# A change to a kernel

A Trainium2 kernel in raw Bass. Each change is traced through the code before it is run; then its result is given, and at the end why.

## The inputs

From the reference program:

~~~python
kernel_name = 'mk_decoder_preln_d4_seqx_r8_54ed21'
~~~

The reference program's inputs, by name, type and shape:

~~~text
x: float32 [4, 256, 256]
ctx_2048: float32 [4, 256, 256]
L0_attn_Wq: float32 [256, 512]
L0_attn_Wk: float32 [256, 256]
L0_attn_Wv: float32 [256, 256]
L0_attn_Wo: float32 [512, 256]
L0_ffn_up_kernel: float32 [256, 1024]
L0_ffn_up_bias: float32 [1024]
L0_ffn_down_kernel: float32 [1024, 256]
L0_ffn_down_bias: float32 [256]
L1_attn_ln1_g: float32 [256]
L1_attn_ln1_b: float32 [256]
L1_attn_ln2_g: float32 [256]
L1_attn_ln2_b: float32 [256]
L1_attn_tm_w: float32 [256]
L1_attn_tm_u: float32 [256]
L1_attn_tm_mu_r: float32 [256]
L1_attn_tm_mu_k: float32 [256]
L1_attn_tm_mu_v: float32 [256]
L1_attn_tm_Wr: float32 [256, 256]
L1_attn_tm_Wk: float32 [256, 256]
L1_attn_tm_Wv: float32 [256, 256]
L1_attn_tm_Wout: float32 [256, 256]
L1_attn_cm_mu_r: float32 [256]
L1_attn_cm_mu_k: float32 [256]
L1_attn_cm_Wr: float32 [256, 256]
L1_attn_cm_Wk: float32 [256, 256]
L1_attn_cm_Wv: float32 [256, 256]
L1_xattn_gamma: float32 []
L1_ffn_down_w: float32 [256, 128]
L1_ffn_down_b: float32 [128]
L1_ffn_up_w: float32 [128, 256]
L1_ffn_up_b: float32 [256]
L1_ffn_router_w: float32 [256, 8]
L1_ffn_router_b: float32 [8]
L1_ffn_shared_w1: float32 [128, 128]
L1_ffn_shared_b1: float32 [128]
L1_ffn_shared_w2: float32 [128, 128]
L1_ffn_shared_b2: float32 [128]
L1_ffn_core_w: float32 [256, 256]
L1_ffn_core_b: float32 [256]
L1_ffn_e0_w1: float32 [128, 128]
L1_ffn_e0_b1: float32 [128]
L1_ffn_e0_w2: float32 [128, 128]
L1_ffn_e0_b2: float32 [128]
L1_ffn_e1_w1: float32 [128, 256]
L1_ffn_e1_b1: float32 [256]
L1_ffn_e1_w2: float32 [256, 128]
L1_ffn_e1_b2: float32 [128]
L1_ffn_e2_w1: float32 [128, 384]
L1_ffn_e2_b1: float32 [384]
L1_ffn_e2_w2: float32 [384, 128]
L1_ffn_e2_b2: float32 [128]
L1_ffn_e3_w1: float32 [128, 512]
L1_ffn_e3_b1: float32 [512]
L1_ffn_e3_w2: float32 [512, 128]
L1_ffn_e3_b2: float32 [128]
L1_ffn_e4_w1: float32 [128, 128]
L1_ffn_e4_b1: float32 [128]
L1_ffn_e4_w2: float32 [128, 128]
L1_ffn_e4_b2: float32 [128]
L1_ffn_e5_w1: float32 [128, 256]
L1_ffn_e5_b1: float32 [256]
L1_ffn_e5_w2: float32 [256, 128]
L1_ffn_e5_b2: float32 [128]
L1_ffn_e6_w1: float32 [128, 384]
L1_ffn_e6_b1: float32 [384]
L1_ffn_e6_w2: float32 [384, 128]
L1_ffn_e6_b2: float32 [128]
L1_ffn_e7_w1: float32 [128, 512]
L1_ffn_e7_b1: float32 [512]
L1_ffn_e7_w2: float32 [512, 128]
L1_ffn_e7_b2: float32 [128]
L2_attn_wq: float32 [256, 256]
L2_attn_wk: float32 [256, 64]
L2_attn_wv: float32 [256, 64]
L2_attn_wo: float32 [256, 256]
L2_ffn_router_w: float32 [16, 256]
L2_ffn_w_gate: float32 [16, 256, 176]
L2_ffn_w_up: float32 [16, 256, 176]
L2_ffn_w_down: float32 [16, 176, 256]
L2_ffn_sh_gate: float32 [256, 704]
L2_ffn_sh_up: float32 [256, 704]
L2_ffn_sh_down: float32 [704, 256]
L2_ffn_sh_gate_w: float32 [256, 1]
L3_attn_wq: float32 [256, 256]
L3_attn_wk: float32 [256, 64]
L3_attn_wv: float32 [256, 64]
L3_attn_wo: float32 [256, 256]
L3_xattn_w: float32 [256]
L3_xattn_u: float32 [256]
L3_ffn_W_up: float32 [1024, 256]
L3_ffn_W_gate: float32 [1024, 256]
L3_ffn_W_down: float32 [256, 1024]
~~~

## The kernel

This version passes the check below. Parts that the changes do not touch are left out, as marked.

~~~python
from contextlib import ExitStack
import numpy as np
import concourse.bass as bass
from concourse import mybir
F32 = mybir.dt.float32
BF16 = mybir.dt.bfloat16
U32 = mybir.dt.uint32
ALU = mybir.AluOpType
ACT = mybir.ActivationFunctionType
AX = mybir.AxisListType.X
P = 128
B, T, D = 4, 256, 256
TT = B * T // P
KD = D // P
CH = 512
NCH = B * T // CH
TPC = CH // P
# ... lines 18 to 31 left out
B_SIZES = {"down": KD * P, "up": D, "router": KD * E1, "sh1": P, "sh2": P, "core": KD * D,
# ... lines 33 to 40 left out
R_SIZES = {"b_dn0": D, "b_up1": D, "b_core": D, "b_router": E1, "gamma": 1}
# ... lines 42 to 96 left out
def build_decoder(nc, x, ctx, wa, wb, wl, w2f, vec, rowv, const, out):
    es = ExitStack()
    def sb(name, shape, dt=F32):
        return es.enter_context(nc.sbuf_tensor(name, shape, dt))
    def sem(name):
        return es.enter_context(nc.semaphore(name))
    X = sb("X", [P, TT, D])
    H = sb("H", [P, TT, D])
    HT = sb("HT", [P, KD, B * T])
    CX = sb("CX", [P, TT, D])
    CXT = sb("CXT", [P, KD, B * T])
# ... lines 108 to 114 left out
    WB = wb_store.enter_context(nc.sbuf_tensor("WB", [P, B_N], F32))
    PS = es.enter_context(nc.psum_tensor("PS", [P, 8, 512], F32))
    gate_rows = nc.dram_tensor("gate_rows", [E2 + 1, B * T], F32, kind="Internal").ap()
    q_parts, k_parts = (nc.dram_tensor(x, [3, D, B * T], BF16, kind="Internal").ap() for x in ("q_parts", "k_parts"))
    xq_parts, xk_parts = (nc.dram_tensor(x, [3, TT * P, D], BF16, kind="Internal").ap() for x in ("xq_parts", "xk_parts"))
# ... lines 120 to 127 left out
    rv = lambda name: part(ROW, R_AT, name)
    cst = lambda name, k=None: part(CST, C_AT, name, k)
    ident = cst("ident")
    def tok(a):
        return a.rearrange("b (h p) d -> p (b h) d", p=P)
    names = ["x_in0", "x_in1", "ctx_in", "const_in", "a_in", "b_in", "late_in", "ctx_turned", "ctx_copied", "masks_made",
             "stats", "moments", "std", "rstd", "normed", "turned", "turned_out",
             "q_staged", "k_staged", "v_staged", "scores", "row_max", "bias", "exps", "turn_a", "turn_b",
             "copied_a", "copied_b", "pv", "den_inv", "heads_out", "head_tmp", "masked",
             "proj", "proj_rot", "rot_free", "rope_cos", "rope_sin", "rope_sum", "v_proj", "v_out", "o_proj", "x_added",
             "up_ps", "act_out", "down_ps", "gate_ps", "mult_out", "dve_chain", "pool_chain", "act_chain", "pe_mark",
             "dve_mark", "act_mark", "pool_mark", "bias_in", "gates", "gates_sent", "gates_back",
             "part_h", "rest", "part_m", "part_l", "parts_out", "stacked0", "stacked1", "stacked2", "stacked3",
             "out_done"] + [f"w_slot{j}" for j in range(RING2)] + [f"g_slot{j}" for j in range(RINGG)]
    S = {n: sem(n) for n in names}
    done = dict.fromkeys(names, 0)
    def link(eng, ins, name):
        done[name] += 1
        ins.then_inc(S[name], 1)
        eng.wait_ge(S[name], done[name])
    def load_all():
        with nc.Block() as block:
            @block.sync
            def _(sp):
                half = TT // 2
# ... lines 153 to 163 left out
    def turn_context():
        with nc.Block() as block:
# ... lines 166 to 179 left out
            def _(act):
                for g in range(TT // 2):
                    act.wait_ge(S["ctx_turned"], g + 1)
                    act.activation(CXT[:, :, g * 256:(g + 1) * 256],
                                   PS[:, g, :].rearrange("p (k n) -> p k n", k=KD), ACT.Copy)
    def layernorm(src, dst, dstT=None, gain=None, shift=None, first=False, rows=None, pre=None, split=None):
        with ExitStack() as st:
            tag = str(nc.next_id())
            stats = st.enter_context(nc.sbuf_tensor("stats" + tag, [P, TT, 6], F32))
            mom = st.enter_context(nc.sbuf_tensor("mom" + tag, [P, TT, 2], F32))
            std = st.enter_context(nc.sbuf_tensor("std" + tag, [P, TT], F32))
            rstd = st.enter_context(nc.sbuf_tensor("rstd" + tag, [P, TT], F32))
# ... lines 192 to 194 left out
            with nc.Block() as block:
                @block.vector
                def _(dve):
                    def measure(g):
# ... lines 199 to 204 left out
                        for t in (2 * g, 2 * g + 1):
                            dve.bn_stats(stats[:, t, :], src[:, t, :]).then_inc(S["stats"], 1)
# ... lines 207 to 209 left out
                    def apply(g):
# ... lines 211 to 213 left out
                        for t in (2 * g, 2 * g + 1):
                            dve.tensor_scalar(dst[:, t, :], src[:, t, :], mom[:, t, 0:1], rstd[:, t:t + 1],
                                              ALU.subtract, ALU.mult).then_inc(S["normed"], 1)
# ... lines 217 to 222 left out
                def _(act):
# ... lines 224 to 229 left out
                    def copy(g):
                        act.wait_ge(S["turned"], d["turned"] + g + 1)
                        src_ps = PS[:, tbank(g), :].rearrange("p (k n) -> p k n", k=KD)
                        if gain is None:
                            act.activation(dstT(slice(0, KD), g), src_ps, ACT.Copy)
# ... lines 235 to 238 left out
                    def high(g):
                        act.wait_ge(S["normed"], d["normed"] + 2 * g + 2)
                        act.activation(split[0][:, g, 0], dst[:, 2 * g:2 * g + 2, :], ACT.Copy).then_inc(S["part_h"], 1)
                    def middle(g):
                        act.wait_ge(S["rest"], d["rest"] + g + 1)
                        act.activation(split[0][:, g, 1], split[1][:, g], ACT.Copy).then_inc(S["part_m"], 1)
                    for g in range(NG + 2):
                        if g < NG:
                            root(g)
                        if split is not None and 1 <= g <= NG:
                            high(g - 1)
                        if split is not None and g >= 2:
# ... lines 251 to 253 left out
                if split is not None:
                    @block.gpsimd
                    def _(pool):
                        def low(g):
                            pool.wait_ge(S["part_m"], d["part_m"] + g + 1)
                            pool.tensor_tensor(split[0][:, g, 2], split[1][:, g], split[0][:, g, 1], ALU.subtract
                                               ).then_inc(S["part_l"], 1)
                        for g in range(NG + 1):
                            if g < NG:
                                pool.wait_ge(S["part_h"], d["part_h"] + g + 1)
                                pool.tensor_tensor(split[1][:, g], dst[:, 2 * g:2 * g + 2, :], split[0][:, g, 0], ALU.subtract
                                                   ).then_inc(S["rest"], 1)
# ... lines 266 to 268 left out
                    def _(sp):
                        for g in range(NG):
                            split[2](sp, g, d)
                if dstT is not None or rows is not None:
                    @block.tensor
                    def _(pe):
                        def product(g):
                            lhs, rhs, nk = rows
                            for t in (2 * g, 2 * g + 1):
                                for k in range(nk):
                                    last = pe.matmul(PS[:, t, 0:D], lhs(k, t), rhs(k), start=k == 0, stop=k == nk - 1)
                                last.then_inc(S["o_proj"], 1)
                        def turn(g):
# ... lines 282 to 284 left out
                            for k in range(KD):
                                for j in range(2):
                                    last = pe.transpose(PS[:, tbank(g), k * 256 + j * P:k * 256 + (j + 1) * P],
                                                        dst[:, 2 * g + j, k * P:(k + 1) * P], ident)
# ... lines 289 to 294 left out
            for n, k in (("stats", TT), ("moments", TT), ("std", NG), ("rstd", NG), ("normed", TT),
                         ("turned", NG if dstT is not None else 0), ("o_proj", TT if rows is not None else 0),
                         *((n, NG if split is not None else 0) for n in ("part_h", "rest", "part_m", "part_l"))):
                done[n] += k
    def add_product(dst):
        def pre(dve, g):
            v = dst[:, 2 * g:2 * g + 2, :]
            link(dve, dve.tensor_tensor(v, v, PS[:, 2 * g:2 * g + 2, 0:D], ALU.add), "dve_chain")
# ... lines 303 to 311 left out
    def attention(hd, units, causal, scale, q_of, k_of, v_of, out_of, softcap=None, gamma=None,
# ... lines 313 to 318 left out
        with ExitStack() as st:
            def tmp(name, shape, dt=F32):
                return st.enter_context(nc.sbuf_tensor(name + tag, shape, dt))
# ... lines 322 to 325 left out
            PR = tmp("PR", [P, 2, 2, 512])
            PT = tmp("PT", [P, 2, 2, 512])
# ... lines 328 to 345 left out
            def batches(eng, body):
                body(0, False, True)
                with eng.Fori(1, B - 1) as bb:
                    body(bb, False)
                body(B - 1, True)
            with nc.Block() as block:
# ... lines 352 to 386 left out
                def _(pe):
# ... lines 388 to 428 left out
                    def product(bb, i):
# ... lines 430 to 438 left out
                        for n in range(2):
                            for what in range(2):
                                for h in range(2):
# ... lines 442 to 444 left out
                                    src = PT[:, i % 2, h, T:width] if n else PT[:, i % 2, h, 0:T]
                                    lhs = VM[:, u % 2, n, quad, 32 * s:32 * s + 32] if what == 0 else cols[:, quad, :]
                                    last = pe.matmul(bank[at:at + 32, what * T + lo:what * T + T], lhs, src,
# ... lines 448 to 466 left out
                def _(dve):
# ... lines 468 to 494 left out
                    def normalise(bb, u):
# ... lines 496 to 500 left out
                        dst, add = out_of(bb, u)
                        to = dst if add is None else OU[:, u % 2, :]
                        for lo in (0, P // 2):
                            hi = P // 2 - lo
                            ins = dve.tensor_tensor(to[lo:lo + P // 2], bank[lo:lo + P // 2, 0:T],
                                                    DI[hi:hi + P // 2, u % 2, :], ALU.mult)
                        ins.then_inc(S["heads_out"], 1)
                        if add is not None:
                            dve.wait_ge(S["heads_out"], U + (3 + d["heads_out"]))
                            dve.scalar_tensor_tensor(dst, OU[:, u % 2, :], 1.0 if gamma is None else gamma, dst,
# ... lines 511 to 527 left out
                def _(act):
                    act.nop().then_inc(S["copied_b"], 1)
                    act.nop().then_inc(S["exps"], 2)
                    def exps(bb, i):
# ... lines 532 to 534 left out
                        if softcap is not None:
                            act.wait_ge(S["scores"], G + (1 + 2 * npair + d["scores"]))
                            for m in range(2):
                                n = P * (m + 1) if causal else T
                                v = PR[:, pr, :, m * T:m * T + n]
                                ins = act.activation(v, PS[:, 2 * pr:2 * pr + 2, m * T:m * T + n], ACT.Tanh, scale=scale / softcap)
                                if m == 1:
                                    ins.then_inc(S["exps"], 1)
                            act.wait_ge(S["exps"], G + (3 + d["exps"]))
                            for m in range(2):
                                n = P * (m + 1) if causal else T
                                v = PR[:, pr, :, m * T:m * T + n]
                                ins = act.activation(v, v, ACT.Exp, scale=softcap)
                            ins.then_inc(S["bias"], 1)
                            return
                        act.wait_ge(S["bias"], G + (1 + d["bias"]))
                        for h in range(2):
                            for m in range(2):
                                n = P * (m + 1) if causal else T
                                ins = act.activation(PR[:, pr, h, m * T:m * T + n], PS[:, 2 * pr + h, m * T:m * T + n],
                                                     ACT.Exp, bias=NB[:, pr, 2 * h + m:2 * h + m + 1], scale=scale)
                        ins.then_inc(S["exps"], 1)
                    def copy(bb, i):
# ... lines 558 to 560 left out
                        act.activation(PT[:, i % 2, 1, 0:width], PS[:, 5, 0:width], ACT.Copy).then_inc(S["copied_b"], 1)
# ... lines 562 to 574 left out
                            ("exps", n + 2), ("turn_a", n), ("turn_b", n + 2), ("copied_a", n + 1),
                            ("copied_b", n + 1), ("pv", n + 2 * npair), ("den_inv", B * units),
                            ("heads_out", B * units + 2), ("masked", n if softcap is not None else 0)):
                done[name] += k
    def project(w, nq, hd, QT, KT, V, arrived=None, split=None, first=None):
        d = dict(done)
        cos = cst(f"cos{hd}", 1)
        sin = cst(f"sin{hd}", 1)
        nchunk = CH // T
        work = [(w["q"], w["qp"], QT, j, c) for j in range(nq) for c in range(NCH)]
        work += [(w["k"], w["kp"], KT, j, c) for j in range(2) for c in range(NCH)]
        if split is not None:
            work = [(a, ap, to, j, c) for c in range(NCH) for (a, ap, to, j, c2) in work if c2 == c]
        NW = len(work) // NCH
        with ExitStack() as st:
            tag = str(nc.next_id())
            if split is not None:
                SPL = st.enter_context(nc.sbuf_tensor("SPL" + tag, [P, NW, 3, CH], BF16))
# ... lines 593 to 598 stand in the diff
                    if arrived is not None:
                        pe.wait_ge(*arrived)
                    for n, (a, ap, _, j, c) in enumerate(work):
                        if n >= 2:
                            pe.wait_ge(S["rope_sin"], d["rope_sin"] + n - 1)
                        for half, wt in enumerate((a, ap)):
                            for k in range(KD):
                                last = pe.matmul(PS[:, 2 * (n % 2) + half, :], wt[:, k, j * P:(j + 1) * P],
                                                 HT[:, k, c * CH:(c + 1) * CH], start=k == 0, stop=k == KD - 1)
                        last.then_inc(S["proj"], 1)
                    for t in range(TT):
                        if t >= 2:
                            pe.wait_ge(S["v_out"], d["v_out"] + t - 1)
                        for k in range(KD):
                            last = pe.matmul(PS[:, 4 + t % 2, 0:D], HT[:, k, t * P:(t + 1) * P], w["v"][:, k, :],
                                             start=k == 0, stop=k == KD - 1)
                        last.then_inc(S["v_proj"], 1)
                @block.vector
                def _(dve):
                    if first is not None:
                        first(dve)
                    for n, (_, _, dst, j, c) in enumerate(work):
                        dve.wait_ge(S["proj"], d["proj"] + n + 1)
                        if split is not None and n >= 2:
                            dve.wait_ge(S["part_l"], d["part_l"] + n - 1)
                        ps = lambda half: PS[:, 2 * (n % 2) + half, :].rearrange("p (b t) -> p b t", t=T)
                        tm = lambda a: a[:, n % 2].rearrange("p (b t) -> p b t", t=T)
                        dve.tensor_tensor(tm(RC), ps(0), cos.to_broadcast([P, nchunk, T]), ALU.mult).then_inc(S["rope_cos"], 1)
                        dve.tensor_tensor(tm(RS), ps(1), sin.to_broadcast([P, nchunk, T]), ALU.mult).then_inc(S["rope_sin"], 1)
                        dve.wait_ge(S["rope_cos"], d["rope_cos"] + n + 1)
                        dve.wait_ge(S["rope_sin"], d["rope_sin"] + n + 1)
                        if split is None:
# ... lines 631 to 666 stand in the diff
        done["v_proj"] += TT
        done["v_out"] += TT
        if split is not None:
            for name in ("rope_sum", "part_h", "rest", "part_m", "part_l"):
                done[name] += len(work)
    def fetch_parts(sp, hd, dst, src, order, name):
        for base in range(2 if hd == 8 else 1):
            for j in range(NSTACK[hd]):
                at = 64 * base + hd * j
                sp.dma_start(dst(base)[at:at + hd], src(order[j], base)).then_inc(S[name], 16)
    def stacked_attention(layer, w, nq, hd, scale, arrived=None):
        QT = HT
        with ExitStack() as s2:
            V = s2.enter_context(nc.sbuf_tensor(f"V{layer}", [P, TT, D], F32))
            r = 32 // hd
            nbase = 2 if hd == 8 else 1
            SQ = s2.enter_context(nc.sbuf_tensor(f"SQ{layer}", [P, D // hd // nbase, B * T], BF16))
            SK = s2.enter_context(nc.sbuf_tensor(f"SK{layer}", [P, nbase, 4, B * T], BF16))
# ... lines 685 to 687 left out
            def fetch(sp, c):
                cs = slice(c * CH, (c + 1) * CH)
                if hd == 8:
                    half = lambda a, which, u: a[which, u * P:(u + 1) * P, cs]
                    q_src = lambda which, u: half(q_parts, which, u).rearrange("(a d) t -> d a t", d=hd)
                    k_src = lambda which, u: half(k_parts, which, u).rearrange("(s r d) t -> d s r t", r=r, d=hd)[:, :, 0]
                else:
                    q_src = lambda which, base: q_parts[which, :, cs].rearrange("(a d) t -> d a t", d=hd)
                    k_src = lambda which, base: k_parts[which, :, cs].rearrange("(a b d) t -> d a b t", a=4, d=hd)[:, :, 0]
                fetch_parts(sp, hd, lambda u: SK[:, u, :, cs], k_src, PARTS_K, f"stacked{c}")
                fetch_parts(sp, hd, lambda u: SQ[:, :, cs], q_src, PARTS_Q, f"stacked{c}")
            NW = nq + 2
            def send(act, SPL, d, n):
                c, j = n // NW, n % NW
                dst, j2 = (q_parts, j) if j < nq else (k_parts, j - nq)
                act.wait_ge(S["part_l"], d["part_l"] + n + 1)
                act.dma_start(dst[:, j2 * P:(j2 + 1) * P, c * CH:(c + 1) * CH].rearrange("a p t -> p a t"), SPL[:, j]
                              ).then_inc(S["parts_out"], 16)
            def split(sp, d):
                sp.wait_ge(S["parts_out"], d["parts_out"] + 16 * NW)
                fetch(sp, 0)
                sp.wait_ge(S["parts_out"], d["parts_out"] + 16 * NW * NCH)
            def zeros(dve):
                dve.memset(SK[64:128, 0], 0.0)
                dve.memset(SK[0:64, 1], 0.0)
            project(w, nq, hd, None, None, V, arrived, (send, split), zeros if hd == 8 else None)
            done["parts_out"] += 16 * NCH * (nq + 2)
            def rest(sp):
                fetch(sp, 1)
            def arrivals(bb):
                c = bb * T // CH if isinstance(bb, int) else 1
                return [(f"stacked{c}", at0[f"stacked{c}"] + NR)]
            per = nq // 2
            def queries(b, u, s, quad, lo, n):
                blk = s * r + quad if hd == 8 else (4 * u + s) * r + quad
                return SQ[0:rows, blk, bass.ds(b * T + lo, n)]
            def keys(b, u, s, quad, lo, n):
                a = SK[0:rows, u, s] if hd == 8 else SK[0:rows, 0, 2 * u + s // 2]
                return a[:, bass.ds(b * T + lo, n)]
            attention(hd, nq, True, scale, q_of=None, k_of=None,
                      v_of=lambda b, u, n: V[:, 2 * b + n, (u // per) * P:(u // per + 1) * P],
                      out_of=lambda b, u: (QT[:, u, bass.ds(b * T, T)], None),
                      stack=(queries, keys, arrivals, rest))
            for c in range(NCH):
                done[f"stacked{c}"] += NR
        return ExitStack(), add_product(X), (lambda k, t: QT[:, k, t * P:(t + 1) * P], lambda k: w["o"][:, k, :], nq)
    def self_attention(layer, w, nq, hd, scale, softcap=None, arrived=None):
        st = ExitStack()
        if True:
            QT = st.enter_context(nc.sbuf_tensor(f"QT{layer}", [P, nq, B * T], F32))
            KT = st.enter_context(nc.sbuf_tensor(f"KT{layer}", [P, 2, B * T], F32))
            V = st.enter_context(nc.sbuf_tensor(f"V{layer}", [P, TT, D], F32))
            project(w, nq, hd, QT, KT, V, arrived)
            per = nq // 2
            attention(hd, nq, True, scale,
                      q_of=lambda b, u: QT[:, u, bass.ds(b * T, T)],
                      k_of=lambda b, u: KT[:, u // per, bass.ds(b * T, T)],
                      v_of=lambda b, u, n: V[:, 2 * b + n, (u // per) * P:(u // per + 1) * P],
                      out_of=lambda b, u: (QT[:, u, bass.ds(b * T, T)], None), softcap=softcap)
        return st, add_product(X), (lambda k, t: QT[:, k, t * P:(t + 1) * P], lambda k: w["o"][:, k, :], nq)
    def stacked_cross(hd, SQ, SK, after):
# ... lines 749 to 751 left out
        head = lambda b, u, s, q, lo, n: bass.ds(((2 * b + u) * 8 + s * r + q) * D + lo, n)
# ... lines 753 to 762 left out
    def quantise_fp4():
# ... lines 764 to 766 left out
        with ExitStack() as st:
            def tmp(name, shape, dt=F32):
                return st.enter_context(nc.sbuf_tensor(name + tag, shape, dt))
# ... lines 770 to 774 left out
            with nc.Block() as block:
                @block.scalar
                def _(act):
# ... lines 778 to 782 left out
                    for g in range(8):
                        act.wait_ge(S["turned"], d["turned"] + g + 1)
                        if g < 4:
                            k, f = g // 2, 4 * (g % 2)
                            dst = wA("up0", KD)[:, k, f * P:(f + 4) * P]
                            act.activation(dst, PS[:, g, :], ACT.Copy)
                        else:
                            f = 2 * (g - 4)
                            act.activation(wA("dn0")[:, f * D:(f + 2) * D], PS[:, g, :], ACT.Copy)
                @block.vector
                def _(dve):
                    L = lambda ins: link(dve, ins, "dve_chain")
# ... lines 795 to 814 left out
                def _(pe):
                    upT, dnT = wA("upT0", 8), wA("dnT0", KD)
                    for g in range(8):
                        pe.wait_ge(S["dve_mark"], d["dve_mark"] + 1 + g // 4)
                        for j in range(4):
                            if g < 4:
                                src = upT[:, 4 * (g % 2) + j, (g // 2) * P:(g // 2 + 1) * P]
                            else:
                                f = 2 * (g - 4) + j // 2
                                src = dnT[:, j % 2, f * P:(f + 1) * P]
                            last = pe.transpose(PS[:, g, j * P:(j + 1) * P], src, ident)
# ... lines 826 to 829 left out
    def mlp(n, up, gate, down, mode, bias=None, scales=None, load=None, gates=None, beside=None):
# ... lines 831 to 833 left out
        with ExitStack() as st:
            def tmp(name, shape, dt=F32):
                return st.enter_context(nc.sbuf_tensor(name + tag, shape, dt))
            AO = tmp("AO", [P, NCH, CH])
            MO = tmp("MO", [P, NCH, CH])
            HO = tmp("HO", [P, NCH, CH])
            with nc.Block() as block:
# ... lines 841 to 845 left out
                def _(pe):
                    def go_up(i, c):
                        if gates is not None and c == 0:
                            pe.wait_ge(S[f"w_slot{i % RING2}"], 16 * (i // RING2 + 1))
                        if i >= 1:
                            name = "mult_out" if two else "act_out"
                            pe.wait_ge(S[name], d[name] + NCH * (i - 1) + c + 1)
                        for half, w in enumerate((up, gate) if two else (up,)):
                            for k in range(KD):
                                last = pe.matmul(PS[:, 2 * c + half, :], w(i, k), HT[:, k, c * CH:(c + 1) * CH],
                                                 start=k == 0, stop=k == KD - 1)
                        last.then_inc(S["up_ps"], 1)
                    def go_down(i, c):
                        src, name = (HO, "pool_mark") if gates is not None else (MO, "mult_out") if two else (AO, "act_out")
                        pe.wait_ge(S[name], d[name] + NCH * i + c + 1)
                        for j in range(TPC):
                            t = c * TPC + j
                            last = pe.matmul(PS[:, 4 + t // 2, (t % 2) * D:(t % 2 + 1) * D], src[:, c, j * P:(j + 1) * P],
# ... lines 864 to 866 left out
                    for c in range(NCH):
                        go_up(0, c)
                    for i in range(n):
                        for c in range(NCH):
# ... lines 871 to 874 left out
                def _(act):
                    for i in range(n):
                        for c in range(NCH):
                            act.wait_ge(S["up_ps"], d["up_ps"] + NCH * i + c + 1)
                            if i >= 1:
                                name = "mult_out" if two else "down_ps"
                                act.wait_ge(S[name], d[name] + NCH * (i - 1) + c + 1)
                            if two:
                                ins = act.activation(AO[:, c], PS[:, 2 * c, :], ACT.Silu,
                                                     scale=1.0 if scales is None else scales[:, 0:1])
                            else:
                                ins = act.activation(AO[:, c], PS[:, 2 * c, :], ACT.Gelu_apprx_tanh, bias=bias[:, i:i + 1])
                            ins.then_inc(S["act_out"], 1)
                if two:
                    @block.vector
                    def _(dve):
                        for i in range(n):
                            for c in range(NCH):
                                dve.wait_ge(S["act_out"], d["act_out"] + NCH * i + c + 1)
                                if i >= 1:
                                    name = "pool_mark" if gates is not None else "down_ps"
                                    dve.wait_ge(S[name], d[name] + NCH * (i - 1) + c + 1)
                                if scales is None:
                                    ins = dve.tensor_tensor(MO[:, c], PS[:, 2 * c + 1, :], AO[:, c], ALU.mult)
                                else:
                                    ins = dve.scalar_tensor_tensor(MO[:, c], PS[:, 2 * c + 1, :], scales[:, 1:2],
                                                                   AO[:, c], ALU.mult, ALU.mult)
                                ins.then_inc(S["mult_out"], 1)
# ... lines 903 to 906 left out
                if bias is not None:
                    @block.gpsimd
                    def _(pool):
                        row = rv("b_dn0").rearrange("p (a n) -> p a n", a=1).to_broadcast([P, TT, D])
                        pool.tensor_tensor(X[:], X[:], row, ALU.add).then_inc(S["pool_mark"], 1)
                if gates is not None:
                    @block.gpsimd
                    def _(pool):
                        for i in range(n):
                            for c in range(NCH):
                                pool.wait_ge(S["mult_out"], d["mult_out"] + NCH * i + c + 1)
                                if c == 0:
                                    pool.wait_ge(S[f"g_slot{i % RINGG}"], 32 * (i // RINGG + 1))
                                if i >= 1:
                                    pool.wait_ge(S["down_ps"], d["down_ps"] + NCH * (i - 1) + c + 1)
                                pool.tensor_tensor(HO[:, c], MO[:, c], gates(i)[:, c * CH:(c + 1) * CH],
                                                   ALU.mult).then_inc(S["pool_mark"], 1)
            for name, k in (("up_ps", NCH * n), ("down_ps", NCH * n), ("act_out", NCH * n),
                            ("mult_out", NCH * n if two else 0),
                            ("pool_mark", NCH * n if gates is not None else 1 if bias is not None else 0)):
                done[name] += k
    def mixing():
        tag = str(nc.next_id())
        st = ExitStack()
        def tmp(name, shape, dt=F32):
            return st.enter_context(nc.sbuf_tensor(name + tag, shape, dt))
        N = tmp("N", [P, TT, D])
# ... lines 934 to 942 left out
        halves = [(j, c) for c in range(NCH) for j in range(KD)]
        NHV = len(halves)
        piece = lambda a, j, c: a[:, j, c * CH:(c + 1) * CH]
# ... lines 946 to 951 left out
        def products(pe, d, n, w, bank, wait=None):
            pe.wait_ge(S["dve_mark"], d["dve_mark"] + KD * (n + 1))
            for m, (j, c) in enumerate(halves):
                if wait is not None:
                    pe.wait_ge(S[wait], d[wait] + m + 1)
                for k in range(KD):
                    last = pe.matmul(PS[:, bank + m, :], w[:, k, j * P:(j + 1) * P],
                                     flat(XM[:, n, k])[:, c * CH:(c + 1) * CH], start=k == 0, stop=k == KD - 1)
# ... lines 960 to 967 left out
        with nc.Block() as block:
            @block.vector
            def _(dve):
                link(dve, dve.tensor_tensor(DF[:], cur, prev, ALU.subtract), "dve_chain")
# ... lines 972 to 997 left out
        with nc.Block() as block:
            @block.vector
            def _(dve):
                link(dve, dve.tensor_tensor(DF[:], cur, prev, ALU.subtract), "dve_chain")
# ... lines 1002 to 1007 left out
            def _(pe):
                products(pe, d, 0, wA("ck", KD), 0)
                pe.wait_ge(S["dve_mark"], d["dve_mark"] + 2 * KD)
                for t in range(TT):
                    for k in range(KD):
                        last = pe.matmul(PS[:, 4 + t // 2, (t % 2) * D:(t % 2 + 1) * D], flat(XM[:, 1, k])[:, t * P:(t + 1) * P],
# ... lines 1014 to 1034 left out
    def route(E, extra, weights, logits_of, gates_of, G, GT):
# ... lines 1036 to 1038 left out
        with ExitStack() as st:
            def tmp(name, shape, dt=F32):
                return st.enter_context(nc.sbuf_tensor(name + tag, shape, dt))
# ... lines 1042 to 1045 left out
            with nc.Block() as block:
# ... lines 1047 to 1068 left out
                def _(dve):
# ... lines 1070 to 1074 left out
                    dve.tensor_tensor(PRB[:], LG[:], wide(r1), ALU.subtract).then_inc(S["dve_mark"], 1)
# ... lines 1076 to 1096 left out
    def experts1():
# ... lines 1098 to 1100 left out
        with ExitStack() as st:
            def tmp(name, shape, dt=F32):
                return st.enter_context(nc.sbuf_tensor(name + tag, shape, dt))
# ... lines 1104 to 1110 left out
            HA = tmp("HA", [P, 4, CH])
            HB = tmp("HB", [P, 4, CH])
# ... lines 1113 to 1118 left out
            def gates_of(dve, L, PRB, RK, LG, r1, r2, wide, d):
                L(dve.tensor_reduce(r2[:], PRB[:], AX, ALU.max))
                dve.tensor_tensor(LG[:], PRB[:], wide(r2), ALU.subtract).then_inc(S["dve_mark"], 1)
# ... lines 1122 to 1129 left out
            work = [(f, c) for f in range(n_all) for c in range(NCH)]
            with nc.Block() as block:
# ... lines 1132 to 1138 left out
                def _(pe):
# ... lines 1140 to 1144 left out
                    def go_up(n):
# ... lines 1146 to 1149 left out
                        pe.matmul(PS[:, n % 2, :], w, GH[:, c * CH:(c + 1) * CH], start=True, stop=True).then_inc(S["up_ps"], 1)
# ... lines 1151 to 1201 left out
                def _(dve):
# ... lines 1203 to 1205 left out
                    for n, (f, c) in enumerate(work):
# ... lines 1207 to 1209 left out
                        if f < NF:
                            ins = dve.scalar_tensor_tensor(HB[:, n % 4, :], HA[:, n % 4, :], gb1[:, f:f + 1],
                                                           GB[:, owner[f], c * CH:(c + 1) * CH], ALU.subtract, ALU.mult)
                        else:
                            ins = dve.tensor_scalar(HB[:, n % 4, :], HA[:, n % 4, :], 0.1, None, ALU.mult)
                        ins.then_inc(S["mult_out"], 1)
# ... lines 1216 to 1219 left out
                    dve.wait_ge(S["down_ps"], d["down_ps"] + len(work))
# ... lines 1221 to 1223 left out
                    for t in range(TT):
                        dve.wait_ge(S["o_proj"], d["o_proj"] + t + 1)
                        dve.tensor_tensor(X[:, t, :], X[:, t, :], PS[:, t % 4, 0:D], ALU.add).then_inc(S["x_added"], 1)
# ... lines 1227 to 1230 left out
    def experts2():
        tag = str(nc.next_id())
        with ExitStack() as st:
            def tmp(name, shape, dt=F32):
                return st.enter_context(nc.sbuf_tensor(name + tag, shape, dt))
# ... lines 1236 to 1249 left out
            def load(sp, d):
                sp.dma_start(gate_rows[:, :], GT[0:E2 + 1, :]).then_inc(S["gates_sent"], 16)
                def weights(i):
                    if i >= RING2:
                        sp.wait_ge(S["down_ps"], d["down_ps"] + NCH * (i - RING2 + 1))
                    sp.dma_start(W2[:, i % RING2, :], w2f[i]).then_inc(S[f"w_slot{i % RING2}"], 16)
                def gates(i):
                    if i >= RINGG:
                        sp.wait_ge(S["pool_mark"], d["pool_mark"] + NCH * (i - RINGG + 1))
# ... lines 1259 to 1273 left out
    def wkv_scan():
# ... lines 1275 to 1277 left out
        with ExitStack() as st:
            def tmp(name, shape, dt=F32):
                return st.enter_context(nc.sbuf_tensor(name + tag, shape, dt))
            O, PN, QN = (tmp(x, [P, NS, T + 1]) for x in ("O", "PN", "QN"))
            A2, E2_, EV, A1 = (tmp(x, [P, NS, T]) for x in ("A2", "E2", "EV", "A1"))
            K = HT[:].rearrange("p k (b t) -> p (k b) t", t=T)
            V = CXT[:].rearrange("p k (b t) -> p (k b) t", t=T)
# ... lines 1285 to 1287 left out
            with nc.Block() as block:
                @block.vector
                def _(dve):
# ... lines 1291 to 1294 left out
                    for s in range(NS):
                        k = s // B
                        ins = dve.tensor_tensor_scan(O[:, s, 1:T + 1], w[:, k:k + 1].to_broadcast([P, T]), K[:, s, :], -1e38,
                                                     ALU.add, ALU.max)
                    L(ins)
                    dve.tensor_tensor(E2_[:], K, new(O), ALU.subtract).then_inc(S["dve_mark"], 1)
                    for k in range(KD):
                        ins = dve.scalar_tensor_tensor(half(A2, k), half(old(O), k), w[:, k:k + 1], half(new(O), k),
                                                       ALU.add, ALU.subtract)
                    ins.then_inc(S["dve_mark"], 1)
# ... lines 1305 to 1307 left out
                    for s in range(NS):
                        dve.tensor_tensor_scan(PN[:, s, 1:T + 1], A2[:, s, :], EV[:, s, :], 0.0, ALU.mult, ALU.add)
                        ins = dve.tensor_tensor_scan(QN[:, s, 1:T + 1], A2[:, s, :], E2_[:, s, :], 0.0, ALU.mult, ALU.add)
                    L(ins)
                    for k in range(KD):
                        ins = dve.scalar_tensor_tensor(half(EV, k), half(K, k), u[:, k:k + 1], half(old(O), k), ALU.add, ALU.max)
                    L(ins)
                    dve.tensor_tensor(A1[:], old(O), EV[:], ALU.subtract).then_inc(S["dve_mark"], 1)
                    for k in range(KD):
                        ins = dve.scalar_tensor_tensor(half(E2_, k), half(K, k), u[:, k:k + 1], half(EV, k), ALU.add, ALU.subtract)
                    ins.then_inc(S["dve_mark"], 1)
# ... lines 1319 to 1348 left out
    def ternary(SC):
        d = dict(done)
        tag = str(nc.next_id())
        with ExitStack() as st:
            def tmp(name, shape, dt=F32):
                return st.enter_context(nc.sbuf_tensor(name + tag, shape, dt))
# ... lines 1355 to 1392 left out
    def cross16(left):
        hd = 16
        NR = 16 * NSTACK[hd]
        with ExitStack() as cs:
# ... lines 1397 to 1403 left out
            with ExitStack() as ss:
                SPL = ss.enter_context(nc.sbuf_tensor("SPLX", [P, TT // 2, 3, 2, D], BF16))
                REST = CX[:].rearrange("p (g t) d -> p g t d", t=2)
                def send(sp, g, d):
                    fetch(sp, g, SK, xk_parts, PARTS_K)
                    sp.wait_ge(S["part_l"], d["part_l"] + g + 1)
                    for t in range(2):
                        sp.dma_start(xq_parts[:, (2 * g + t) * P:(2 * g + t + 1) * P, :].rearrange("a p c -> p a c"),
                                     SPL[:, g, :, t]).then_inc(S["parts_out"], 16)
                    if g == TT // 2 - 1:
                        sp.wait_ge(S["parts_out"], d["parts_out"] + 16 * TT)
# ... lines 1415 to 1419 left out
            def rest(sp):
# ... lines 1421 to 1428 left out
    def context_parts():
        st = ExitStack()
        SPL = st.enter_context(nc.sbuf_tensor("SPLC", [P, 3, TT, D], BF16))
        REST = st.enter_context(nc.sbuf_tensor("RESTC", [P, TT, D], F32))
        def vector(dve):
# ... lines 1434 to 1437 left out
            dve.tensor_tensor(SPL[:, 2], REST[:], SPL[:, 1], ALU.subtract).then_inc(S["part_l"], 1)
        def sync(sp, d):
            sp.wait_ge(S["part_l"], d["part_l"] + 1)
            for k in range(3):
                sp.dma_start(xk_parts[k].rearrange("(t p) c -> p t c", p=P), SPL[:, k]).then_inc(S["parts_out"], 16)
            sp.wait_ge(S["parts_out"], d["parts_out"] + 48)
# ... lines 1444 to 1460 left out
        st, vector, sync = context_parts()
# ... lines 1462 to 1569 left out
~~~

## The check

Each version is built for the chip and then run in the instruction-level simulator with its race detector on. The run must end, and the outputs must be finite and agree with the reference within bounds. A version can fail by a data race, a semaphore race, a deadlock, NaN or inf, wrong values, a read of memory that it has not written, or a refusal by the build. The simulator fills memory that was never written with NaN and refuses most reads of bytes that still belong to an earlier tile.

## Change 1, to the kernel above

~~~diff
--- before.py
+++ after.py
@@ -593,6 +593,12 @@
             RC = st.enter_context(nc.sbuf_tensor("RC" + tag, [P, 2, CH], F32))
             RS = st.enter_context(nc.sbuf_tensor("RS" + tag, [P, 2, CH], F32))
             ROT, REST = RC, RS
+            def values_out(eng):
+                for t in range(TT):
+                    eng.wait_ge(S["v_proj"], d["v_proj"] + t + 1)
+                    dst, src = V[:, t, :], PS[:, 4 + t % 2, 0:D]
+                    ins = eng.tensor_copy(dst, src) if split is not None else eng.activation(dst, src, ACT.Copy)
+                    ins.then_inc(S["v_out"], 1)
             with nc.Block() as block:
                 @block.tensor
                 def _(pe):
@@ -631,36 +637,41 @@
                             dve.tensor_tensor(dst[:, j, c * CH:(c + 1) * CH], RC[:, n % 2], RS[:, n % 2], ALU.add)
                         else:
                             dve.tensor_tensor(ROT[:, n % 2], RC[:, n % 2], RS[:, n % 2], ALU.add).then_inc(S["rope_sum"], 1)
+                    if split is not None:
+                        values_out(dve)
                 if split is not None:
                     @block.gpsimd
                     def _(pool):
-                        for n in range(len(work)):
-                            spl = SPL[:, n % NW]
-                            pool.wait_ge(S["rope_sum"], d["rope_sum"] + n + 1)
-                            pool.wait_ge(S["part_h"], d["part_h"] + n + 1)
-                            pool.tensor_tensor(REST[:, n % 2], ROT[:, n % 2], spl[:, 0], ALU.subtract).then_inc(S["rest"], 1)
-                            pool.wait_ge(S["part_m"], d["part_m"] + n + 1)
-                            pool.tensor_tensor(spl[:, 2], REST[:, n % 2], spl[:, 1], ALU.subtract).then_inc(S["part_l"], 1)
+                        for n in range(len(work) + 1):
+                            if n < len(work):
+                                pool.wait_ge(S["rope_sum"], d["rope_sum"] + n + 1)
+                                pool.wait_ge(S["part_h"], d["part_h"] + n + 1)
+                                pool.tensor_tensor(REST[:, n % 2], ROT[:, n % 2], SPL[:, n % NW, 0], ALU.subtract
+                                                   ).then_inc(S["rest"], 1)
+                            if n:
+                                m = n - 1
+                                pool.wait_ge(S["part_m"], d["part_m"] + m + 1)
+                                pool.tensor_tensor(SPL[:, m % NW, 2], REST[:, m % 2], SPL[:, m % NW, 1], ALU.subtract
+                                                   ).then_inc(S["part_l"], 1)
                     @block.sync
                     def _(sp):
                         split[1](sp, d)
                 @block.scalar
                 def _(act):
-                    for n in range(len(work) if split is not None else 0):
-                        spl = SPL[:, n % NW]
-                        if n:
-                            split[0](act, SPL, d, n - 1)
-                        if n >= NW:
-                            act.wait_ge(S["parts_out"], d["parts_out"] + 16 * NW)
-                        act.wait_ge(S["rope_sum"], d["rope_sum"] + n + 1)
-                        act.activation(spl[:, 0], ROT[:, n % 2], ACT.Copy).then_inc(S["part_h"], 1)
-                        act.wait_ge(S["rest"], d["rest"] + n + 1)
-                        act.activation(spl[:, 1], REST[:, n % 2], ACT.Copy).then_inc(S["part_m"], 1)
-                    if split is not None:
-                        split[0](act, SPL, d, len(work) - 1)
-                    for t in range(TT):
-                        act.wait_ge(S["v_proj"], d["v_proj"] + t + 1)
-                        act.activation(V[:, t, :], PS[:, 4 + t % 2, 0:D], ACT.Copy).then_inc(S["v_out"], 1)
+                    if split is None:
+                        values_out(act)
+                        return
+                    for n in range(len(work) + 2):
+                        if n < len(work):
+                            if n >= NW:
+                                act.wait_ge(S["parts_out"], d["parts_out"] + 16 * (n - NW + 1))
+                            act.wait_ge(S["rope_sum"], d["rope_sum"] + n + 1)
+                            act.activation(SPL[:, n % NW, 0], ROT[:, n % 2], ACT.Copy).then_inc(S["part_h"], 1)
+                        if 1 <= n <= len(work):
+                            act.wait_ge(S["rest"], d["rest"] + n)
+                            act.activation(SPL[:, (n - 1) % NW, 1], REST[:, (n - 1) % 2], ACT.Copy).then_inc(S["part_m"], 1)
+                        if n >= 2:
+                            split[0](act, SPL, d, n - 2)
         done["proj"] += len(work)
         done["rope_cos"] += len(work)
         done["rope_sin"] += len(work)
~~~

### Trace

1. The diff, hunk by hunk.
- New `values_out(eng)` copies `PS[:, 4 + t % 2, 0:D]` to `V[:, t, :]` and increments `v_out`: `tensor_copy` under split, `activation` otherwise.
- The vector block calls it after the rope loop when split.
- Pool loop: low part of `n - 1` now comes after the rest of `n`; `REST`, `SPL`, `rest`, `part_l`.
- Scalar loop: three stages over `len(work) + 2` trips (high `n`, middle `n - 1`, send `n - 2`); the `parts_out` wait goes from `16 * NW` to `16 * (n - NW + 1)`.

2. Value copies. `PE` fills bank 4 + t % 2 and increments `v_proj`; the copier waits for t + 1. For t = 2 `PE` waits `v_out` ≥ base + 1, so bank 4 has been read. For t = 7 it waits base + 6, so bank 5 of t = 5 is free. VectorE may read PSUM and write fp32 to SBUF; rope uses banks 0 to 3. The count is still TT = 8. Can the later copies starve `PE`? The vector loop waits for the rope products and, from n = 2, for `part_l`; `PE` issues the rope products before any V product, and when split neither pool nor scalar waits for `v_proj` or `v_out`, so these copies close no cycle. Without split, the scalar `return` follows the same eight copies as before. This part closes.

3. Work size. `stacked_attention` has `NW = nq + 2` in its own scope; `project` has `NW = len(work) // NCH` = (2·nq + 4) / 2 = nq + 2, the same number. The work is ordered by chunk. With nq = 2 as an example, NW = 4 and `len(work)` = 8. The printed lines do not fix nq, but nq ≥ 2 follows from `per = nq // 2` being a divisor.

4. Progress of the pipeline. Trip 0: scalar waits `rope_sum` 1, writes high 0. Pool trip 0 makes rest 0. Scalar trip 1: high 1, then `rest` 1, middle 0. Pool trip 1: rest 1, `part_m` 1, low 0. Scalar trip 2: high 2 needs `rope_sum` 3, whose vector step n = 2 waits `part_l` ≥ 1, given by pool trip 1 without anything from scalar trip 2. Middle trip 5: vector waits `part_l` 4, that is low 3, in pool trip 4, which needs high 4 and middle 3, both in scalar trip 4. Last: scalar trip 8 does middle 7 after `rest` 8 and sends 6; trip 9 sends 7 after `part_l` 8, which pool trip 8 supplies. The chain does not block.

5. Double buffers `ROT` = `RC` and `REST` = `RS`. Does vector step n overwrite slot n % 2 too soon? It waits `part_l` ≥ n - 1, so low n - 2 has finished. That low waited on middle n - 2, which waited on rest n - 2, which waited on high n - 2, so every reader of `RC` and `RS` in the slot is done. Pool writes `REST` n only after `rope_sum` n + 1, when vector has read `RS`. Low m reads `REST` m after `part_m`, itself behind `rest`, so the same-engine read is covered by semaphores. This closes.

6. `SPL` slot reuse. Slot n % 4 is still being read by send n - 4, a DMA issued from scalar. The lines are `act.wait_ge(S["parts_out"], d["parts_out"] + 16 * (n - NW + 1))` and, in `send`, `act.dma_start(...).then_inc(S["parts_out"], 16)`. Trip k issues send k - 2. Before trip 4's wait, trips 2 and 3 have issued sends 0 and 1. The wait is base + 16. Is the 16 certain to be send 0's?

7. Nothing in trips 2 and 3 waits for send 0 to finish before send 1 goes out. Both increment the one semaphore `parts_out`. The Trainium skill, on DMA semaphores, says each DMA's engines post their +1 independently, and that with two DMAs in flight on one semaphore a wait for the earlier count can be filled by the later one's early completions; it also says completion is not FIFO per issuing engine. So base + 16 can be, for instance, 10 from send 0 and 6 from send 1. The scalar write of `SPL[:, 0, 0]` could then meet send 0's read of the same bytes, and the wait is one that different increments can meet.

8. Later trips. Trip 5 waits base + 32 with sends 0, 1, 2 issued; trip 6 waits 48 with 0 to 3 issued; trip 7 waits 64 with 0 to 4 issued. Each has one issued send more than its count. For larger nq the number in flight at trip NW is NW - 2, at least two, and the wait is still base + 16. The ambiguity does not depend on nq.

9. What held before. The old trip n = NW came after sends 0 to NW - 1, all of them, and waited for 16·NW, the full sum, so no other increment existed to stand in. Later old trips waited for the same value, already reached.

10. The sync queue. `sp.wait_ge(S["parts_out"], d["parts_out"] + 16 * NW)` guards `fetch(sp, 0)`, which reads chunk 0 of `q_parts` and `k_parts`. In the new order, scalar trip 6 issues send 4 after only the ambiguous wait for 48, so send 4's increments can help reach 64 while send 3 has not landed. Previously send 4 went out only after scalar itself saw 64. This is a second wait that different increments can meet. The final wait for 16·NW·NCH is a full sum and is exact.

11. Remaining: pool writes `SPL[:, m % NW, 2]` only behind high and middle of the same item, so it hangs on the same scalar wait. The pool operands are SBUF, legal there. `V` is written in full before the block ends. No space is added.

12. Forecast. No cycle, no unwritten read and no refusal appears. The fault present on every schedule is structural: the scalar wait for base + 16 at trip NW with two or more sends on one semaphore, followed by the sync wait for 16·NW. The `SPL` overwrite and the DRAM read before landing are its consequences and depend on timing. A race detector should report the ambiguous semaphore wait first.

Verdict before the run: it fails with a semaphore race (chance of passing: 6 in 100).

### Result

The version failed with a semaphore race.

~~~text
SemaphoreRace: Activation (I-5825) waits for semaphore $163 parts_out >= 64, which can be met by Activation (I-5817) (incremented it to 64) and also by Activation (I-5823) (incremented it to 80): on hardware the wait may pass after either.
~~~

## Trying a fix

Step 7 found it: I-5825 is the scalar wait for base + 16, likely with base 48 and NW 4, so I-5817 is send 0 (64) and I-5823 send 1 (80). The wait must count every send issued, `n - 2`, which also closes step 10.

~~~diff
--- before.py
+++ after.py
@@ -665,5 +665,5 @@
                         if n < len(work):
                             if n >= NW:
-                                act.wait_ge(S["parts_out"], d["parts_out"] + 16 * (n - NW + 1))
+                                act.wait_ge(S["parts_out"], d["parts_out"] + 16 * (n - 2))
                             act.wait_ge(S["rope_sum"], d["rope_sum"] + n + 1)
                             act.activation(SPL[:, n % NW, 0], ROT[:, n % 2], ACT.Copy).then_inc(S["part_h"], 1)
~~~

Before trip n's wait exactly sends 0 to n - 3 are issued, so 16 * (n - 2) is a full sum and covers send n - NW, as NW is at least 4. Trip NW + 2 waits for 16 * NW before issuing send NW, which makes the sync wait exact. All counted sends are already issued, so no cycle forms; counts and space are unchanged. The remaining risk is a second fault hidden behind this one. Chance of passing: 92 in 100.

The patched version passed the check.

The pass confirms the full-sum wait and, through the wait in trip NW + 2, the sync wait for `16 * NW`; it does not prove the likely base 48, which rests on left-out lines, while NW 4 follows from the printed lines of `q_parts` and `send`. The patched version was not run on a chip. "The wait must count every send issued" is too strong: a semaphore per slot would also do. The cure over-orders: from trip NW on, scalar drains the latest send too, losing that overlap.

## Why change 1 failed

The rule comes from the Trainium skill on DMA semaphores: a DMA's engines finish independently, so a count shared by DMAs in flight proves that a given one of them has landed only at the full sum. Before the change the first wait took all NW sends issued, and later sends followed it. A chip could be harmed too: scalar may overwrite `SPL[:, 0, 0]` while send 0 still reads it (not run).

The trace in hindsight. Steps 6 to 8 decided it, step 9 names the old protection correctly, and step 10 found a second wait with the same weakness, which the message does not name. Step 3 is wrong that the printed lines do not fix nq: `q_parts` has D = 256 rows in each part and `send` writes P = 128 of them, at `j2 * P`, for each of the nq query items, so nq is at most 2, hence exactly 2, and NW is 4. For that size, trips 4 to 7 have two to five sends issued against counts of one to four; the patched version waits for two to five. Step 10's sync wait needed no edit of its own: send NW is now issued only after scalar has seen all `16 * NW`, and an increment ordered after the counted ones is safe. Step 4's absence of a cycle holds in the patched version, whose scalar wait counts sends already issued.

To carry over. When a change pipelines DMA issue and waits for partial counts on a shared semaphore, count the DMAs issued before each wait; if more can be out than the count covers, and the extra ones are ordered neither after the wait nor after the increments it counts, they can satisfy it and the earliest buffer is not proven free.
